# Cross-attention with residual, then a ternary-weight feed-forward block, over batches

A Trainium2 kernel in raw Bass, and a series of changes to it. Each change is traced through the code, then its result is given.

The first block loops over batches: each batch of `x` is normalised and projected, and scores come from half-precision parts stacked in `stack`, with the negated row maxima in its last two rows. The second block loops over tiles of 128 rows and runs the quantised feed-forward, using `g`, `gn`, `y2_p` and `res`, and adds the residual back from `out`. Five instruction streams (sync, Pool, vector, scalar, tensor) run skewed steps, so a step handles several batches at different stages. Most working buffers have two slots chosen by step parity, and a few have four. Within a block, counting semaphores order the engines, with thresholds mostly computed from the batch or tile index.

## The inputs

The reference program's inputs, by name, type and shape:

~~~text
x: float32 [64, 256, 256]
ctx_768: float32 [64, 120, 192]
L0_xattn_Wq: float32 [256, 256]
L0_xattn_Wk: float32 [192, 256]
L0_xattn_Wv: float32 [192, 256]
L0_xattn_Wo: float32 [256, 256]
L0_xattn_bo: float32 [256]
L0_ffn_ln1_g: float32 [256]
L0_ffn_ln1_b: float32 [256]
L0_ffn_w1: float32 [1024, 256]
L0_ffn_b1: float32 [1024]
L0_ffn_ln2_g: float32 [1024]
L0_ffn_ln2_b: float32 [1024]
L0_ffn_w2: float32 [256, 1024]
L0_ffn_b2: float32 [256]
~~~

## The kernel

This version passes the check below. Parts that the changes do not touch are left out, as marked.

~~~python
from contextlib import ExitStack
import numpy as np
import concourse.bass as bass
from concourse import mybir
P = 128
ALU = mybir.AluOpType
ACT = mybir.ActivationFunctionType
AX = mybir.AxisListType
F32 = mybir.dt.float32
F16 = mybir.dt.float16
BF16 = mybir.dt.bfloat16
HEADS = 8
LN_EPS = 1e-5
QMAX = 127.0
CLIP = 1e-5
MAGIC = 12582912.0
def live(b, n):
    return not isinstance(b, int) or 0 <= b < n
def after(eng, sem, count):
    if not (isinstance(count, int) and count <= 0):
        eng.wait_ge(sem, count)
def steps(eng, first, last, skew_first, skew_last, body, unroll=2, aside={}):
    skew_last -= (skew_last - skew_first) % unroll
    for i in range(first, skew_first):
        body(i, i % unroll)
        if i in aside:
            aside[i]()
    with eng.Fori(skew_first, skew_last - unroll + 1, unroll) as i:
        for n in range(unroll):
            body(i + n, n)
    for i in range(skew_last, last):
        body(i, i % unroll)
        if i in aside:
            aside[i]()
def xattn_ffn(nc, x, ctx_kv, wq, wk, wv, wo, bo, ln1_g, ln1_b, w1, b1, ln2_g, ln2_b, w2, b2, out):
    NB, ROWS, D = x.shape
    _, KV, DC = ctx_kv.shape
    F = w1.shape[0]
    T = ROWS // P
    C = D // P
    CP = DC // 2
    FC = F // P
    HD = D // HEADS
    HC = HEADS // C
    SCALE = float(HD) ** -0.5
    TERMS = 3 * HD
    STACK = TERMS + 2
    NBIAS = 6
    with ExitStack() as ctx:
        def sb(name, shape, dt=F32, scope=ctx):
            return scope.enter_context(nc.sbuf_tensor(name, shape, dt))
        def sem(name):
            return ctx.enter_context(nc.semaphore(name))
        banks = ctx.enter_context(nc.psum_tensor("banks", [P, 8, 512], F32))
# ... lines 55 to 61 left out
        SR = 32 // (C * T)
# ... lines 63 to 135 left out
        nmt_done = sem("nmt_done")
        nm_stacked = [sem(f"nm_stacked{p}") for p in range(2)]
        sc_ps = sem("sc_ps")
        probs_done = sem("probs_done")
        aggr_done = sem("aggr_done")
        ov_ps = sem("ov_ps")
# ... lines 142 to 154 left out
        bias_kept = sem("bias_kept")
        split_chain = sem("split_chain")
        bias_done = sem("bias_done")
        hq_done = sem("hq_done")
        xr_loaded = [sem(f"xr_loaded{p}") for p in range(2)]
        x1_stored = [sem(f"x1_stored{p}") for p in range(2)]
        xr_done = sem("xr_done")
        h_centred = sem("h_centred")
        hq_cast = sem("hq_cast")
        res_loaded = [sem(f"res_loaded{p}") for p in range(2)]
        xt_p = bank[0].rearrange("p (c n) -> p c n", c=C)
        y_p = bank[0].rearrange("p (t n) -> p t n", t=T)
        q_p = bank[1].rearrange("p (c n) -> p c n", c=C)
        ctxt_p = bank[2][0:CP, 0:2 * KV].rearrange("p (c n) -> p c n", c=2)
        v_p = bank[2][0:KV, 512 - D:512]
        k_p = bank[3][:, 0:C * KV].rearrange("p (c n) -> p c n", c=C)
        s_p = pair_a
        nmt_p = pair_a[0:2 * HEADS, 0, 0:ROWS // 2].bitcast(F16)
        sc_p = pair_b
        o_p = pair_b[:, 0, :].rearrange("p (c n) -> p c n", c=C)
# ... lines 175 to 188 left out
        v_sb = sb("v_sb", [KV, 2, D], scope=attn_mem)
        stack = sb("stack", [STACK, 2, 2, HC, C, ROWS], F16, scope=attn_mem)
        neg_max = sb("neg_max", [P, 2, T, HEADS], scope=attn_mem)
        nm_part = sb("nm_part", [P, 2, T, 2 * HEADS], F16, scope=attn_mem)
        nm_t = sb("nm_t", [2 * HEADS, 2, ROWS], F16, scope=attn_mem)
        probs = sb("probs", [KV, 2, HEADS, ROWS], scope=attn_mem)
# ... lines 195 to 216 left out
        def left(b):
            return min(b, NB) if isinstance(b, int) else b
        N_CONST = 6 + C * T
        with nc.Block() as block:
            @block.sync
            def _(sp):
                for dst, src in (
                    (wk_sb[:, :, :], wk.rearrange("(c p) n -> p c n", p=CP)),
                    (wq_sb[:, :, :], wq.rearrange("(c p) n -> p c n", p=P)),
                    (wv_sb[:, :, :], wv.rearrange("(c p) n -> p c n", p=CP)),
                    (wo_sb[:, :, :], wo.rearrange("(c p) n -> p c n", p=P)),
                    (bo_bc[:, :], bo.rearrange("(a n) -> a n", a=1).to_broadcast([P, D])),
                ):
                    sp.dma_start(dst, src).then_inc(s_load, 16)
                def load_ffn_weights():
                    for dst, src in (
                        (w1_raw[:, :, :], w1.rearrange("(c p) n -> p c n", p=P)),
                        (w2_raw[:, :, :], w2.rearrange("(c p) n -> p c n", p=P)),
                        (b1_row[:, :], b1.rearrange("(a n) -> a n", a=1)),
                    ):
                        sp.dma_start(dst, src).then_inc(w_load, 16)
                    for dst, src in ((g1_bc, ln1_g), (b1n_bc, ln1_b), (b2_bc, b2)):
                        n = src.shape[0]
                        sp.dma_start(dst[:, :], src.rearrange("(a n) -> a n", a=1).to_broadcast([P, n])).then_inc(rows_load, 16)
                def place_bias():
                    sp.wait_ge(s_b1, 4)
                    for n, part in enumerate((0, 1, 2, 0, 1, 0)):
                        sp.dma_start(bias_mov[n:n + 1, :], b1_part[0:1, part, :]).then_inc(bias_load, 16)
                aside = {-4: load_ffn_weights, 3: place_bias}
                def restack(b, p):
                    sp.wait_ge(qlo_done, b + 1)
                    for n, (q, k) in enumerate(((0, 2), (1, 2), (0, 3))):
                        for j in range(HC):
                            sp.dma_start(stack[HD * n:HD * n + HD, p, :, j, :, :],
                                         parts[HD * j:HD * j + HD, p, q:k + 1:k - q, :, :]).then_inc(stacked[p], 16)
                def step(i, n):
                    p = n % 2
                    b = i - 2
                    if live(b, NB):
                        sp.wait_ge(h_centred, b + 1)
                        sp.dma_start(out[b].rearrange("(t p) n -> p t n", p=P), xr[:, p, :, :]).then_inc(x1_stored[p], 16)
                    if live(i, NB):
                        after(sp, x1_stored[p], (i - p) * 8)
                        sp.dma_start(xr[:, p, :, :], x[i].rearrange("(t p) n -> p t n", p=P)).then_inc(xr_loaded[p], 16)
                    if live(i + 2, NB):
                        restack(i + 2, p)
                    b = i + 4
                    if live(b, NB):
                        after(sp, ctxt_ps, b - 1)
                        sp.dma_start(ctx_in[:, p, :], ctx_kv[b]).then_inc(ctx_loaded[p], 16)
                sp.wait_ge(stack_ready, 4)
                steps(sp, A0, A1, L0, L1, step, 4, aside)
                for p in range(2):
                    sp.wait_ge(x1_stored[p], NB * 8)
                sp.wait_ge(bias_load, 16 * NBIAS)
            @block.gpsimd
            def _(pool):
# ... lines 274 to 298 left out
                def mean_weight():
                    pool.wait_ge(s_prep, 6)
                aside = {-5: identities, -3: spreading, 1: mean_weight}
                def load(b, p):
                    after(pool, xn_done, b - 1)
                    pool.dma_start(x_in[:, p, :, :], x[b].rearrange("(t p) n -> p t n", p=P)).then_inc(x_loaded[p], 16)
                def step(i, n):
                    p, q = n % 2, 1 - n % 2
                    b = i - 1
                    if live(b, NB):
                        pool.wait_ge(xr_loaded[q], (b - q) * 8 + 16)
                        for t in range(T):
                            last = pool.tensor_tensor(xr[:, q, t, :], xr[:, q, t, :], bo_bc[:, :], ALU.add)
                        last.then_inc(xr_done, 1)
                    if live(i + 5, NB):
                        load(i + 5, 1 - p)
                    b = i + 4
                    if live(b, NB):
                        pool.wait_ge(stats_done, b + 1)
                        pool.tensor_tensor(x_r[:, p, :], x_ve[:, p, :], neg_half[:, 0:T], ALU.pow).then_inc(pool_chain, 1)
                        after(pool, xt_ps, b - 1)
                        pool.wait_ge(pool_chain, b + 1)
                    c = i - 3
                    if live(c, NB):
                        after(pool, bias_kept, c - 1)
                        pool.wait_ge(h_scales, c + 1)
                        pool.tensor_tensor(h_qs[:, q, :], h_inv[:, q, :], q_max[:, :], ALU.mult)
                        pool.tensor_tensor(h_a[:, q, :], h_inv[:, q, :], inv_dq1[:, 0:1].to_broadcast([P, T]), ALU.mult).then_inc(split_chain, 1)
                    if live(b, NB):
                        for t in range(T):
                            last = pool.tensor_scalar(xn[:, p, t, :], x_in[:, p, t, :], x_nm[:, p, t:t + 1],
                                                      x_r[:, p, t:t + 1], ALU.add, ALU.mult)
                        last.then_inc(xn_done, 1)
                    b = i - 3
                    if live(b, NB):
                        pool.wait_ge(split_chain, b * 5 + 1)
                        pool.tensor_tensor(bias_p[:, q, :, 0:3], h_a[:, q, :].unsqueeze(2).to_broadcast([P, T, 3]),
                                           ones[:, 0:3 * T].rearrange("p (t n) -> p t n", t=T), ALU.mult).then_inc(split_chain, 1)
                        for t in range(T):
                            last = pool.tensor_scalar(h[:, q, t, :], h[:, q, t, :], h_qs[:, q, t:t + 1], MAGIC,
                                                      ALU.mult, ALU.add)
                        last.then_inc(hq_done, 1)
                        pool.wait_ge(split_chain, b * 5 + 2)
                        pool.tensor_tensor(h_res[:, q, :], h_a[:, q, :], bias_p[:, q, :, 0], ALU.subtract).then_inc(split_chain, 1)
                        pool.wait_ge(split_chain, b * 5 + 3)
                        pool.tensor_tensor(bias_p[:, q, :, 3:5], h_res[:, q, :].unsqueeze(2).to_broadcast([P, T, 2]),
                                           ones[:, 0:2 * T].rearrange("p (t n) -> p t n", t=T), ALU.mult).then_inc(split_chain, 1)
                        pool.wait_ge(split_chain, b * 5 + 4)
                        pool.tensor_tensor(h_res2[:, q, :], h_res[:, q, :], bias_p[:, q, :, 3], ALU.subtract).then_inc(split_chain, 1)
                        pool.wait_ge(split_chain, b * 5 + 5)
                        pool.tensor_tensor(bias_p[:, q, :, 5], h_res2[:, q, :], ones[:, 0:T], ALU.mult).then_inc(bias_done, 1)
                    b = i - 1
                    if live(b, NB):
                        pool.wait_ge(x1_norm, b + 1)
                        pool.tensor_tensor(f_r1[:, q, :], f_ve[:, q, :], neg_half[:, 0:T], ALU.pow).then_inc(f_chain, 1)
                        pool.wait_ge(f_chain, b * 6 + 1)
                        pool.tensor_tensor(f_sq[:, q, :], f_r1[:, q, :], f_r1[:, q, :], ALU.mult).then_inc(f_chain, 1)
                        pool.wait_ge(f_chain, b * 6 + 2)
                        pool.tensor_tensor(f_v2[:, q, :], f_sq[:, q, :], f_mv[:, q, :, 1], ALU.mult).then_inc(f_chain, 1)
                        pool.wait_ge(f_chain, b * 6 + 3)
                        pool.tensor_tensor(f_e2[:, q, :], f_v2[:, q, :], eps_t[:, :], ALU.add).then_inc(f_chain, 1)
                        pool.wait_ge(f_chain, b * 6 + 4)
                        pool.tensor_tensor(f_r2[:, q, :], f_e2[:, q, :], neg_half[:, 0:T], ALU.pow).then_inc(f_chain, 1)
                        pool.wait_ge(f_chain, b * 6 + 5)
                        pool.tensor_tensor(f_r[:, q, :], f_r1[:, q, :], f_r2[:, q, :], ALU.mult).then_inc(f_chain, 1)
                steps(pool, A0, A1, L0, L1, step, 4, aside)
            @block.vector
            def _(dve):
# ... lines 367 to 371 left out
                def fixed_rows():
                    for p in range(2):
                        dve.memset(stack[:, p, 1, :, :, :], 1.0).then_inc(stack_ready, 1)
                        dve.memset(parts[:, p, 2:4, :, KV:ROWS], 0.0).then_inc(stack_ready, 1)
                def magnitudes():
                    dve.wait_ge(w_load, 16 * 3)
                    for m, w in enumerate((w1_raw, w2_raw)):
                        dve.tensor_reduce(w_abs[:, m:m + 1], w[:, :, :], AX.XY, ALU.add,
                                          apply_absolute_value=True).then_inc(s_prep, 1)
                def ternary(m, w, wt):
                    dve.tensor_scalar(w[:, :, :], w[:, :, :], w_inv[:, m:m + 1], MAGIC, ALU.mult, ALU.add).then_inc(s_prep, 1)
                    dve.wait_ge(s_prep, 7 + 3 * m)
                    dve.tensor_scalar(w[:, :, :], w[:, :, :], MAGIC, 1.0, ALU.subtract, ALU.min).then_inc(s_prep, 1)
                    dve.wait_ge(s_prep, 8 + 3 * m)
                    dve.tensor_scalar(wt[:, :, :], w[:, :, :], -1.0, None, ALU.max).then_inc(s_prep, 1)
                def mean_magnitude():
                    rows()
                    dve.wait_ge(s_wtr, 1)
                    dve.tensor_scalar(w_mean[:, :], pair_b[:, 0, 0:2], 1.0 / (F * D), CLIP, ALU.mult, ALU.max).then_inc(s_prep, 1)
                    dve.wait_ge(s_prep, 3)
                    dve.reciprocal(w_inv[:, :], w_mean[:, :]).then_inc(s_prep, 1)
                    dve.tensor_scalar(dq_w[:, :], w_mean[:, :], 1.0 / QMAX, None, ALU.mult).then_inc(s_prep, 1)
                    dve.wait_ge(s_prep, 5)
                    dve.tensor_scalar(inv_dq1[:, :], w_inv[:, 0:1], QMAX, None, ALU.mult).then_inc(s_prep, 1)
                def first_weight():
                    ternary(0, w1_raw, w1_q)
                def second_weight():
                    ternary(1, w2_raw, w2_q)
                def rows():
                    dve.wait_ge(rows_load, 16 * 3)
                    dve.wait_ge(s_const, N_CONST)
                def split_bias():
                    dve.tensor_copy(b1_part[:, 0, :], b1_row[:, :]).then_inc(s_b1, 1)
                    dve.wait_ge(s_b1, 1)
                    dve.tensor_tensor(b1_res[:, :], b1_row[:, :], b1_part[:, 0, :], ALU.subtract).then_inc(s_b1, 1)
                    dve.wait_ge(s_b1, 2)
                    dve.tensor_copy(b1_part[:, 1, :], b1_res[:, :]).then_inc(s_b1, 1)
                    dve.wait_ge(s_b1, 3)
                    dve.tensor_tensor(b1_part[:, 2, :], b1_res[:, :], b1_part[:, 1, :], ALU.subtract).then_inc(s_b1, 1)
                aside = {-5: fixed_rows, -2: magnitudes, -1: mean_magnitude, 0: first_weight, 1: second_weight, 2: split_bias}
                def step(i, n):
                    p, q = n % 2, 1 - n % 2
                    def negated_max(b, q, t):
                        dve.wait_ge(max_ps, b * T + t + 1)
                        dve.tensor_reduce(neg_max[:, q, t, :].rearrange("p (h g) -> p g h", g=C),
                                          s_p[:, :, 0:HC * KV].rearrange("p g (h k) -> p g h k", h=HC),
                                          AX.X, ALU.max, negate=True).then_inc(max_done, 1)
# ... lines 419 to 443 left out
                    if live(b, NB):
                        dve.wait_ge(aggr_done, b + 1)
                        dve.tensor_scalar(x_nm[:, p, :], x_mv[:, p, :, 0], -1.0, None, ALU.mult)
                        dve.tensor_scalar(x_ve[:, p, :], x_mv[:, p, :, 1], LN_EPS, None, ALU.add).then_inc(stats_done, 1)
                    c = i - 2
                    if live(c, NB):
# ... lines 450 to 466 left out
                    if live(b, NB):
                        negated_max(b, q, 1)
                        after(dve, nmt_ps, b - 1)
                        dve.wait_ge(max_done, b * T + T)
                        dve.tensor_copy(nm_part[:, q, :, 0:HEADS], neg_max[:, q, :, :]).then_inc(nm_done, 1)
                        dve.wait_ge(nm_done, b * 2 + 1)
                        dve.tensor_tensor(nm_part[:, q, :, HEADS:2 * HEADS], neg_max[:, q, :, :],
                                          nm_part[:, q, :, 0:HEADS], ALU.subtract).then_inc(nm_done, 1)
                    if live(i, NB):
                        dve.wait_ge(o_ps, i + 1)
# ... lines 477 to 484 left out
                    if live(i, NB):
# ... lines 486 to 488 left out
                        dve.wait_ge(spread_ps, i + 1)
                        dve.tensor_tensor(o_t[:, p, :, :], spread_p, o_t[:, p, :, :], ALU.mult).then_inc(on_done, 1)
                    if live(b, NB):
                        if not live(i, NB):
# ... lines 493 to 500 left out
                    if live(b, NB):
                        dve.wait_ge(x1_chain, b + 1)
                        dve.tensor_scalar(f_ve[:, q, :], f_mv[:, q, :, 1], LN_EPS, None, ALU.add).then_inc(x1_norm, 1)
                    if live(c, NB):
                        dve.wait_ge(h_chain, c * 3 + 2)
# ... lines 506 to 514 left out
                    if live(b, NB):
                        dve.wait_ge(bias_done, b + 1)
                        dve.tensor_tensor(bias_row[:, b, :, :], bias_p[:, q, :, :],
                                          ones[:, 0:T * NBIAS].rearrange("p (t n) -> p t n", t=T), ALU.mult).then_inc(bias_kept, 1)
                    if live(c, NB):
                        dve.wait_ge(h_chain, c * 3 + 3)
# ... lines 521 to 524 left out
            def _(act):
                def place_weights():
                    for n in range(1, C + 3):
                        act.wait_ge(s_wtr, n + 1)
                        t = (w1_t[:, n - 1, :] if n <= C else
                             w2_t[:, 4 * (n - C - 1):4 * (n - C), :].rearrange("p f n -> p (f n)"))
                        act.activation(t, pair_b[:, n % 2, :].bitcast(BF16), ACT.Copy).then_inc(s_wcp, 1)
                aside = {NB: place_weights}
                def exps(b, p, units):
                    for u in units:
                        if u == 0:
                            after(act, o_ps, b - 1)
                        act.wait_ge(sc_ps, b * 4 + u + 1)
                        act.activation(probs[:, p, 2 * u:2 * u + 2, :],
                                       sc_p[0:KV, u % 2, :].rearrange("p (h n) -> p h n", h=2),
                                       ACT.Exp, scale=SCALE).then_inc(probs_done, 1)
                def step(i, n):
                    p, q = n % 2, 1 - n % 2
                    b = i + 2
                    if live(b, NB):
                        after(act, stacked[p], (b - p) * 96)
                        act.wait_ge(k_ps, b + 1)
                        act.activation(parts[:, p, 2, :, 0:KV], k_p, ACT.Copy).then_inc(khi_done, 1)
                        act.wait_ge(q_ps, b + 1)
                        act.activation(parts[:, p, 0, :, :], q_p, ACT.Copy).then_inc(qhi_done, 1)
                    if live(i, NB):
                        exps(i, p, (0, 1, 2, 3))
                    if live(i, NB):
                        after(act, y_ps, i - 1)
                        act.wait_ge(ov_ps, i + 1)
                        act.activation(o_t[:, p, :, :], o_p, ACT.Copy).then_inc(ot_done, 1)
                    b = i + 3
                    if live(b, NB):
                        act.wait_ge(ctxt_ps, b + 1)
                        act.activation(ctx_t[:, q, :, :], ctxt_p, ACT.Copy).then_inc(ctxt_done, 1)
                        act.wait_ge(xt_ps, b + 1)
                        act.activation(xt[:, q, :, :], xt_p, ACT.Copy).then_inc(xt_done, 1)
                    b = i + 2
                    if live(b, NB):
                        act.wait_ge(v_ps, b + 1)
                        act.activation(v_sb[:, p, :], v_p, ACT.Copy).then_inc(v_done, 1)
                    b = i + 1
                    if live(b, NB):
                        after(act, sc_ps, 4 * (b - 1))
                        after(act, nm_stacked[q], (b - q) * 16)
                        act.wait_ge(nmt_ps, b + 1)
                        act.activation(nm_t[:, q, :], nmt_p, ACT.Copy).then_inc(nmt_done, 1)
                        act.wait_ge(nmt_done, b + 1)
                        for n in range(2):
                            r = TERMS + n
                            act.dma_start(stack[r:r + 1, q, 0, :, :, :],
                                          nm_t[n * HEADS:(n + 1) * HEADS, q, :]).then_inc(nm_stacked[q], 16)
                    b = i - 3
                    if live(b, NB):
                        act.wait_ge(hq_done, b + 1)
                        act.activation(hq[:, b, :, :], h[:, q, :, :], ACT.Copy, bias=-MAGIC).then_inc(hq_cast, 1)
                steps(act, A0, A1, L0, L1, step, 4, aside)
            @block.tensor
            def _(pe):
                def scores(b, p, units):
                    for u in units:
                        if u == 0:
                            pe.wait_ge(nm_stacked[p], (b - p) * 16 + 32)
                            after(pe, ot_done, b)
                        after(pe, probs_done, b * 4 + u - 1)
                        for n in range(2):
                            h = 2 * u + n
                            last = pe.matmul(sc_p[0:KV, u % 2, n * ROWS:(n + 1) * ROWS],
                                             stack[:, p, 1, h % HC, h // HC, 0:KV], stack[:, p, 0, h % HC, h // HC, :],
                                             start=True, stop=True)
                        last.then_inc(sc_ps, 1)
                def maxima(b, p, t):
                    if t == 0:
                        after(pe, nmt_done, b)
                        pe.wait_ge(stacked[p], (b - p) * 96 + 192)
                    after(pe, max_done, b * T + t)
                    for h in range(HEADS):
                        last = pe.matmul(s_p[:, h // HC, (h % HC) * KV:(h % HC + 1) * KV],
                                         stack[0:TERMS, p, 0, h % HC, h // HC, t * P:(t + 1) * P],
                                         stack[0:TERMS, p, 1, h % HC, h // HC, 0:KV], start=True, stop=True)
                    last.then_inc(max_ps, 1)
                pe.wait_ge(s_id, 6)
                pe.wait_ge(s_load, 16 * 5)
                def sum_magnitudes():
                    pe.wait_ge(s_prep, 2)
                    pe.wait_ge(s_const, N_CONST)
                    pe.matmul(pair_b[:, 0, 0:2], ones[:, :], w_abs[:, :], start=True, stop=True).then_inc(s_wtr, 1)
                def turn_first():
                    pe.wait_ge(s_prep, 9)
                    for c in range(C):
                        for f in range(FC):
                            mm = pe.transpose(pair_b[:, (c + 1) % 2, 64 * f:64 * f + 64].bitcast(BF16),
                                              w1_q[:, f, c * P:(c + 1) * P], ident_b[:, :])
                        mm.then_inc(s_wtr, 1)
                def turn_second():
                    pe.wait_ge(s_prep, 12)
                    for g in range(2):
                        n = C + 1 + g
                        pe.wait_ge(s_wcp, n - 2)
                        for f in range(4):
                            for c in range(C):
                                o = 64 * (2 * f + c)
                                mm = pe.transpose(pair_b[:, n % 2, o:o + 64].bitcast(BF16),
                                                  w2_q[:, c, (4 * g + f) * P:(4 * g + f + 1) * P], ident_b[:, :])
                        mm.then_inc(s_wtr, 1)
                def last_constants():
                    pe.wait_ge(stack_ready, 4)
                    pe.wait_ge(s_spread, 1 + C * T * HC)
                def before_scores():
                    sum_magnitudes()
                    last_constants()
                    pe.wait_ge(s_prep, 3)
                def turn_weights():
                    turn_first()
                    turn_second()
                aside = {-1: before_scores, NB: turn_weights}
                def step(i, n):
                    p, q = n % 2, 1 - n % 2
                    def project(t):
                        if t == 0:
                            after(pe, xt_done, left(i + 3))
                            pe.wait_ge(on_done, i)
                        for c in range(C):
                            last = pe.matmul(y_p[:, t, :], o_t[:, q, c, t * P:(t + 1) * P],
                                             wo_sb[:, c, :], start=(c == 0), stop=(c == C - 1))
                        if t == T - 1:
                            last.then_inc(y_ps, 1)
                    def query(b, m):
                        if m == 0:
                            after(pe, qlo_done, b)
                            pe.wait_ge(xt_done, b + 1)
                        for c in range(C):
                            last = pe.matmul(q_p[:, m, :], wq_sb[:, c, m * P:(m + 1) * P],
                                             xt[:, q, c, :], start=(c == 0), stop=(c == C - 1))
                        if m == C - 1:
                            last.then_inc(q_ps, 1)
# ... lines 661 to 663 left out
                        scores(i, p, (0, 1))
                    if live(i - 1, NB):
                        project(1)
                    if live(i, NB):
                        scores(i, p, (2, 3))
                    if live(i + 1, NB):
                        maxima(i + 1, q, 0)
                    if live(i, NB):
                        pe.wait_ge(v_done, i + 1)
                        pe.wait_ge(probs_done, i * 4 + 4)
                        for c in range(C):
                            for j in range(HC):
                                h = HC * c + j
                                last = pe.matmul(o_p[32 * j:32 * j + 32, c, :], v_sb[:, p, h * HD:(h + 1) * HD],
                                                 probs[:, p, h, :], start=True, stop=True, skip_group_check=True)
                        last.then_inc(ov_ps, 1)
                        for c in range(C):
                            for t in range(T):
                                for j in range(HC):
                                    last = pe.matmul(sum_p[32 * j:32 * j + 32, :], sum_sel[0:KV, c * T + t, :],
                                                     probs[:, p, HC * c + j, t * P:(t + 1) * P],
# ... lines 685 to 739 left out
        NT = NB * T
# ... lines 741 to 750 left out
        g_ve = sb("g_ve", [P, 2])
        g_r = sb("g_r", [P, 2])
        gn = sb("gn", [P, 4, F])
        g_max = sb("g_max", [P, 2])
        g_clip = sb("g_clip", [P, 2])
        g_inv = sb("g_inv", [P, 2])
        g_qs = sb("g_qs", [P, 2])
        g_dq = sb("g_dq", [P, 4])
        g_t = sb("g_t", [P, 2, FC, P], BF16)
        res = sb("res", [P, 2, D])
        gains_loaded = sem("gains_loaded")
        ht_ps = sem("ht_ps")
        ht_done = sem("ht_done")
        u_ps = sem("u_ps")
        gelu_done = sem("gelu_done")
        gnm_done = sem("gnm_done")
        ssq_done = sem("ssq_done")
        gr_chain = sem("gr_chain")
        gr_done = sem("gr_done")
        g_centred = sem("g_centred")
        g_chain = sem("g_chain")
        g_scales = sem("g_scales")
        gdq_done = sem("gdq_done")
        gqs_done = sem("gqs_done")
        gq_done = sem("gq_done")
        res_done = sem("res_done")
        gt_ps = sem("gt_ps")
        gt_done = sem("gt_done")
        y2_ps = sem("y2_ps")
        out_done = sem("out_done")
        stored = [sem(f"stored{p}") for p in range(2)]
        gt_p = banks[:, 0:2, :].rearrange("p g (f n) -> p (g f) n", n=P)
        y2_p = bank[2][:, 0:D]
        ht_p = bank[3][:, 0:C * P // 2].bitcast(BF16).rearrange("p (c n) -> p c n", c=C)
        biast_p = bank[3][0:NBIAS, 512 - P:512]
        u_p = [pair_a.rearrange("p a n -> p (a n)"), pair_b.rearrange("p a n -> p (a n)")]
        out_rows = out.rearrange("b (t p) n -> (b t) p n", p=P)
        A0, A1, L0, L1 = -4, NT + 3, 8, NT - 4
        with nc.Block() as block:
            @block.sync
            def _(sp):
                for dst, src in ((g2_bc, ln2_g), (b2n_bc, ln2_b)):
                    sp.dma_start(dst[:, :], src.rearrange("(a n) -> a n", a=1).to_broadcast([P, F])).then_inc(gains_loaded, 16)
                def step(j, n):
                    q = 1 - n % 2
                    if live(j - 3, NT):
                        sp.wait_ge(out_done, j - 2)
                        sp.dma_start(out_rows[j - 3], res[:, q, :]).then_inc(stored[q], 16)
                    b = j - 1
                    if live(b, NT):
                        after(sp, stored[q], (b - q) * 8)
                        sp.dma_start(res[:, q, :], out_rows[b]).then_inc(res_loaded[q], 16)
                steps(sp, A0, A1, L0, L1, step, 8)
                for p in range(2):
                    sp.wait_ge(stored[p], NT * 8)
            @block.gpsimd
            def _(pool):
                def step(j, n):
                    p, q = n % 2, 1 - n % 2
                    r = n % 4
                    b = j + 2
                    if live(b, NT):
                        after(pool, g_centred, b - 1)
                        pool.wait_ge(gelu_done, b + 1)
                        pool.tensor_tensor(g_nm[:, p:p + 1], g_sum[:, p:p + 1], neg_inv_f[:, 0:1], ALU.mult).then_inc(gnm_done, 1)
                    if live(b, NT):
                        after(pool, g_chain, j * 3 + 1)
                        pool.wait_ge(ssq_done, b + 1)
                        pool.tensor_tensor(g_var[:, p:p + 1], g_ssq[:, p:p + 1], inv_f3[:, 0:1], ALU.mult).then_inc(gr_chain, 1)
                        pool.wait_ge(gr_chain, b * 2 + 1)
                        pool.tensor_tensor(g_ve[:, p:p + 1], g_var[:, p:p + 1], eps_t[:, 0:1], ALU.add).then_inc(gr_chain, 1)
                        pool.wait_ge(gr_chain, b * 2 + 2)
                        pool.tensor_tensor(g_r[:, p:p + 1], g_ve[:, p:p + 1], neg_half[:, 0:1], ALU.pow).then_inc(gr_done, 1)
                    b = j - 2
                    if live(b, NT):
                        pool.wait_ge(res_loaded[p], (b - p) * 8 + 16)
                        pool.tensor_tensor(res[:, p, :], res[:, p, :], b2_bc[:, :], ALU.add).then_inc(res_done, 1)
                    if live(j, NT):
                        pool.wait_ge(g_scales, j + 1)
                        pool.tensor_tensor(g_qs[:, p:p + 1], g_inv[:, p:p + 1], q_max[:, 0:1], ALU.mult).then_inc(gqs_done, 1)
                        pool.wait_ge(gqs_done, j + 1)
                        pool.tensor_tensor(g_dq[:, r:r + 1], g_clip[:, p:p + 1], dq_w[:, 1:2], ALU.mult).then_inc(gdq_done, 1)
                        pool.tensor_scalar(gn[:, r, :], gn[:, r, :], g_qs[:, p:p + 1], MAGIC,
                                           ALU.mult, ALU.add).then_inc(gq_done, 1)
                steps(pool, A0, A1, L0, L1, step, 8)
            @block.vector
            def _(dve):
                dve.wait_ge(gains_loaded, 32)
                def step(j, n):
                    p, q = n % 2, 1 - n % 2
                    r, r1 = n % 4, (n + 1) % 4
                    if live(j, NT):
                        dve.wait_ge(g_centred, j + 1)
                        dve.wait_ge(gr_done, j + 1)
                        dve.scalar_tensor_tensor(out=gn[:, r, :], in0=gn[:, r, :], scalar=g_r[:, p:p + 1],
                                                 in1=b2n_bc[:, :], op0=ALU.mult, op1=ALU.add).then_inc(g_chain, 1)
                    if live(j - 3, NT):
                        dve.wait_ge(res_done, j - 2)
                        dve.wait_ge(gdq_done, j - 2)
                        dve.wait_ge(y2_ps, j - 2)
                        dve.scalar_tensor_tensor(out=res[:, q, :], in0=y2_p, scalar=g_dq[:, r1:r1 + 1],
                                                 in1=res[:, q, :], op0=ALU.mult, op1=ALU.add).then_inc(out_done, 1)
                    if live(j, NT):
                        dve.wait_ge(g_chain, j * 3 + 1)
                        dve.tensor_reduce(g_max[:, p:p + 1], gn[:, r, :], AX.X, ALU.max,
                                          apply_absolute_value=True).then_inc(g_chain, 1)
                    if live(j + 1, NT):
                        after(dve, gt_ps, j - 2)
                        dve.wait_ge(gnm_done, j + 2)
                        dve.scalar_tensor_tensor(out=gn[:, r1, :], in0=g[:, q, :], scalar=g_nm[:, q:q + 1],
                                                 in1=g2_bc[:, :], op0=ALU.add, op1=ALU.mult).then_inc(g_centred, 1)
                    if live(j, NT):
                        dve.wait_ge(g_chain, j * 3 + 2)
                        dve.tensor_scalar(g_clip[:, p:p + 1], g_max[:, p:p + 1], CLIP, None, ALU.max).then_inc(g_chain, 1)
                        dve.wait_ge(g_chain, j * 3 + 3)
                        dve.reciprocal(g_inv[:, p:p + 1], g_clip[:, p:p + 1]).then_inc(g_scales, 1)
                steps(dve, A0, A1, L0, L1, step, 8)
            @block.scalar
            def _(act):
                def step(j, n):
                    p, q = n % 2, 1 - n % 2
                    b = j + 2
                    if live(b, NT):
                        after(act, g_centred, b - 1)
                        act.wait_ge(u_ps, b + 1)
                        act.activation(g[:, p, :], u_p[p], ACT.Gelu, scale=h_dq_rows[:, b, :],
                                       accum_out=g_sum[:, p:p + 1]).then_inc(gelu_done, 1)
                    b = j - 2
                    if live(b, NT):
                        act.wait_ge(gt_ps, b + 1)
                        after(act, y2_ps, b - 1)
                        act.activation(g_t[:, p, :, :], gt_p, ACT.Copy, bias=-MAGIC).then_inc(gt_done, 1)
                    b = j + 2
                    if live(b, NT):
                        act.wait_ge(gelu_done, b + 1)
                        after(act, gr_chain, (b - 2) * 2 + 1)
                        act.activation(g_dev[:, p, :], g[:, p, :], ACT.Square, scale=-float(F),
                                       bias=g_sum[:, p:p + 1], accum_out=g_ssq[:, p:p + 1]).then_inc(ssq_done, 1)
                    b = j + 4
                    if live(b, NT):
                        act.wait_ge(ht_ps, b + 1)
                        after(act, u_ps, b - 1)
                        act.activation(h_t[:, p, :, :], ht_p, ACT.Copy)
                        act.activation(bias_st[:, p, :], biast_p, ACT.Copy).then_inc(ht_done, 1)
                steps(act, A0, A1, L0, L1, step, 8)
            @block.tensor
            def _(pe):
                def step(j, n):
                    p, q = n % 2, 1 - n % 2
                    r2 = (n - 2) % 4
                    b = j - 2
                    if live(b, NT):
                        pe.wait_ge(gq_done, b + 1)
                        after(pe, gt_done, b)
                        for f in range(FC):
                            last = pe.transpose(gt_p[:, f, :], gn[:, r2, f * P:(f + 1) * P], ident[:, :])
                        last.then_inc(gt_ps, 1)
                    b = j + 4
                    if live(b, NT):
                        after(pe, ht_done, b)
                        for c in range(C):
                            pe.transpose(ht_p[:, c, :], hq_rows[:, b, c * P:(c + 1) * P], ident_b[:, :])
                        pe.matmul(biast_p, bias_rows[:, b, :], ident_b[:, :], start=True, stop=True).then_inc(ht_ps, 1)
                    b = j + 3
                    if live(b, NT):
                        pe.wait_ge(ht_done, b + 1)
                        after(pe, gelu_done, b - 1)
                        for n in range(F // 512):
                            cols = slice(n * 512, (n + 1) * 512)
                            for c in range(C):
                                pe.matmul(u_p[q][:, cols], h_t[:, q, c, :], w1_t[:, c, cols],
                                          start=(c == 0), stop=False)
                            last = pe.matmul(u_p[q][:, cols], bias_st[:, q, :], bias_mov[:, cols],
                                             start=False, stop=True)
                        last.then_inc(u_ps, 1)
                    b = j - 2
                    if live(b, NT):
                        pe.wait_ge(gt_done, b + 1)
                        after(pe, out_done, b)
                        for f in range(FC):
                            last = pe.matmul(y2_p, g_t[:, p, f, :], w2_t[:, f, :],
                                             start=(f == 0), stop=(f == FC - 1))
                        last.then_inc(y2_ps, 1)
                steps(pe, A0, A1, L0, L1, step, 8)
INS = ["x", "ctx_768", "L0_xattn_Wq", "L0_xattn_Wk", "L0_xattn_Wv", "L0_xattn_Wo", "L0_xattn_bo",
       "L0_ffn_ln1_g", "L0_ffn_ln1_b", "L0_ffn_w1", "L0_ffn_b1", "L0_ffn_ln2_g", "L0_ffn_ln2_b",
       "L0_ffn_w2", "L0_ffn_b2"]
def kernel(**inputs):
# ... lines 939 to 942 left out
    for name in INS:
        a = np.ascontiguousarray(inputs[name])
        arrays[f"in_{name}"] = a
        args.append(nc.dram_tensor(f"in_{name}", a.shape, mybir.dt.from_np(a.dtype), kind="ExternalInput").ap())
    out = nc.dram_tensor("out", inputs["x"].shape, F32, kind="ExternalOutput").ap()
# ... lines 948 to 951 left out
~~~

## The check

Each version is built for the chip and then run in the instruction-level simulator with its race detector on. The run must end, and the outputs must be finite and agree with the reference within bounds. A version can fail by a data race (a PSUM bank conflict among them), a semaphore race, a deadlock, NaN or inf, wrong values, a read of memory that it has not written, or a refusal by the build. The simulator fills memory that was never written with NaN and refuses most reads of bytes that still belong to an earlier tile.

## Change 1, to the kernel above

~~~diff
--- before.py
+++ after.py
@@ -255,11 +255,11 @@
                     if live(b, NB):
                         sp.wait_ge(h_centred, b + 1)
                         sp.dma_start(out[b].rearrange("(t p) n -> p t n", p=P), xr[:, p, :, :]).then_inc(x1_stored[p], 16)
+                    if live(i + 2, NB):
+                        restack(i + 2, p)
                     if live(i, NB):
                         after(sp, x1_stored[p], (i - p) * 8)
                         sp.dma_start(xr[:, p, :, :], x[i].rearrange("(t p) n -> p t n", p=P)).then_inc(xr_loaded[p], 16)
-                    if live(i + 2, NB):
-                        restack(i + 2, p)
                     b = i + 4
                     if live(b, NB):
                         after(sp, ctxt_ps, b - 1)
@@ -566,14 +566,11 @@
                     b = i + 1
                     if live(b, NB):
                         after(act, sc_ps, 4 * (b - 1))
-                        after(act, nm_stacked[q], (b - q) * 16)
+                        after(act, nm_stacked[q], (b - q) * 8)
                         act.wait_ge(nmt_ps, b + 1)
                         act.activation(nm_t[:, q, :], nmt_p, ACT.Copy).then_inc(nmt_done, 1)
                         act.wait_ge(nmt_done, b + 1)
-                        for n in range(2):
-                            r = TERMS + n
-                            act.dma_start(stack[r:r + 1, q, 0, :, :, :],
-                                          nm_t[n * HEADS:(n + 1) * HEADS, q, :]).then_inc(nm_stacked[q], 16)
+                        act.dma_start(stack[TERMS:STACK, q, 0, :, :, :], nm_t[:, q, :]).then_inc(nm_stacked[q], 16)
                     b = i - 3
                     if live(b, NB):
                         act.wait_ge(hq_done, b + 1)
@@ -584,7 +581,7 @@
                 def scores(b, p, units):
                     for u in units:
                         if u == 0:
-                            pe.wait_ge(nm_stacked[p], (b - p) * 16 + 32)
+                            pe.wait_ge(nm_stacked[p], (b - p) * 8 + 16)
                             after(pe, ot_done, b)
                         after(pe, probs_done, b * 4 + u - 1)
                         for n in range(2):
@@ -670,8 +667,8 @@
                         maxima(i + 1, q, 0)
                     if live(i, NB):
                         pe.wait_ge(v_done, i + 1)
-                        pe.wait_ge(probs_done, i * 4 + 4)
                         for c in range(C):
+                            pe.wait_ge(probs_done, i * 4 + 3 + c)
                             for j in range(HC):
                                 h = HC * c + j
                                 last = pe.matmul(o_p[32 * j:32 * j + 32, c, :], v_sb[:, p, h * HD:(h + 1) * HD],
@@ -757,6 +754,7 @@
         g_qs = sb("g_qs", [P, 2])
         g_dq = sb("g_dq", [P, 4])
         g_t = sb("g_t", [P, 2, FC, P], BF16)
+        y2 = sb("y2", [P, 2, D])
         res = sb("res", [P, 2, D])
         gains_loaded = sem("gains_loaded")
         ht_ps = sem("ht_ps")
@@ -777,6 +775,7 @@
         gt_ps = sem("gt_ps")
         gt_done = sem("gt_done")
         y2_ps = sem("y2_ps")
+        y2_done = sem("y2_done")
         out_done = sem("out_done")
         stored = [sem(f"stored{p}") for p in range(2)]
         gt_p = banks[:, 0:2, :].rearrange("p g (f n) -> p (g f) n", n=P)
@@ -821,6 +820,11 @@
                         pool.tensor_tensor(g_ve[:, p:p + 1], g_var[:, p:p + 1], eps_t[:, 0:1], ALU.add).then_inc(gr_chain, 1)
                         pool.wait_ge(gr_chain, b * 2 + 2)
                         pool.tensor_tensor(g_r[:, p:p + 1], g_ve[:, p:p + 1], neg_half[:, 0:1], ALU.pow).then_inc(gr_done, 1)
+                    b = j - 3
+                    if live(b, NT):
+                        pool.wait_ge(y2_done, b + 1)
+                        pool.wait_ge(res_done, b + 1)
+                        pool.tensor_tensor(res[:, q, :], res[:, q, :], y2[:, q, :], ALU.add).then_inc(out_done, 1)
                     b = j - 2
                     if live(b, NT):
                         pool.wait_ge(res_loaded[p], (b - p) * 8 + 16)
@@ -844,12 +848,6 @@
                         dve.wait_ge(gr_done, j + 1)
                         dve.scalar_tensor_tensor(out=gn[:, r, :], in0=gn[:, r, :], scalar=g_r[:, p:p + 1],
                                                  in1=b2n_bc[:, :], op0=ALU.mult, op1=ALU.add).then_inc(g_chain, 1)
-                    if live(j - 3, NT):
-                        dve.wait_ge(res_done, j - 2)
-                        dve.wait_ge(gdq_done, j - 2)
-                        dve.wait_ge(y2_ps, j - 2)
-                        dve.scalar_tensor_tensor(out=res[:, q, :], in0=y2_p, scalar=g_dq[:, r1:r1 + 1],
-                                                 in1=res[:, q, :], op0=ALU.mult, op1=ALU.add).then_inc(out_done, 1)
                     if live(j, NT):
                         dve.wait_ge(g_chain, j * 3 + 1)
                         dve.tensor_reduce(g_max[:, p:p + 1], gn[:, r, :], AX.X, ALU.max,
@@ -869,12 +867,19 @@
             def _(act):
                 def step(j, n):
                     p, q = n % 2, 1 - n % 2
+                    r1 = (n + 1) % 4
                     b = j + 2
                     if live(b, NT):
                         after(act, g_centred, b - 1)
                         act.wait_ge(u_ps, b + 1)
                         act.activation(g[:, p, :], u_p[p], ACT.Gelu, scale=h_dq_rows[:, b, :],
                                        accum_out=g_sum[:, p:p + 1]).then_inc(gelu_done, 1)
+                    b = j - 3
+                    if live(b, NT):
+                        act.wait_ge(y2_ps, b + 1)
+                        act.wait_ge(gdq_done, b + 1)
+                        after(act, out_done, b - 1)
+                        act.activation(y2[:, q, :], y2_p, ACT.Copy, scale=g_dq[:, r1:r1 + 1]).then_inc(y2_done, 1)
                     b = j - 2
                     if live(b, NT):
                         act.wait_ge(gt_ps, b + 1)
@@ -926,7 +931,7 @@
                     b = j - 2
                     if live(b, NT):
                         pe.wait_ge(gt_done, b + 1)
-                        after(pe, out_done, b)
+                        after(pe, y2_done, b)
                         for f in range(FC):
                             last = pe.matmul(y2_p, g_t[:, p, f, :], w2_t[:, f, :],
                                              start=(f == 0), stop=(f == FC - 1))
~~~

The change issues `restack` before the `xr` load, merges the two `nm_t` DMAs, splits the `probs_done` wait by `c`, and replaces the vector engine's `res` update with a scalar-engine copy into `y2` and a Pool add. Two things are to be checked: whether one DMA fills both `stack` rows under the new `nm_stacked` counts, and whether `g_clip` is rewritten only after Pool's read two steps earlier.

`nm_t[:, q, :]` has 16 rows, and `stack[TERMS:STACK, q, 0, :, :, :]` has two rows of HC * C = 8 times ROWS elements, so eight `nm_t` rows land in each. The DMA adds 16 and slot p serves every second batch: earlier batches leave `(b - p) * 8`, and `scores` awaits 16 more. Both rows are covered.

At step j the vector engine rewrites the slot of `g_clip` that Pool's `g_dq` product read in step j - 2. Before the rewrite, `dve.wait_ge(gnm_done, j + 2)` is met in Pool's step j - 1, past the read, but it stands under `if live(j + 1, NT)`. At j = NT - 1 it is skipped, and the diff deletes `dve.wait_ge(res_done, j - 2)`, also met in Pool's step j - 1.

There remain `dve.wait_ge(gr_done, j + 1)` and the `gnm_done` wait of step NT - 2. Both are signalled in Pool's step NT - 3, ahead of its `g_dq` product, so the last `g_clip` write races with that read. The `reciprocal` into `g_inv` has the same gap against `g_qs`, but it comes after the `g_clip` write.

Verdict: it fails with a data race.

Result: the version failed with a data race.

~~~text
RaceCondition: Single-core race (core 0)
WRITE(g_clip) without proper synchronization with prior op READ(g_clip) which is Pool instruction #2513, but this WRITE is only synchronized with Pool instructions through #2509.
Prior Instruction I-5543 :  PL TensorTensor wait:S[gqs_done]>=126 out=[dt.float32@g_dq_set+1:[[4, 128], [1, 1]]] in=[dt.float32@g_clip_set+1:[[2, 128], [1, 1]], dt.float32@dq_w_set+1:[[2, 128], [1, 1]]] op=AluOpType.mult  update:S[gdq_done]++1
[cut]
~~~

## Change 2, to the kernel above

This one passes the check and is taken as given; a later change starts from it.

~~~diff
--- before.py
+++ after.py
@@ -255,11 +255,11 @@
                     if live(b, NB):
                         sp.wait_ge(h_centred, b + 1)
                         sp.dma_start(out[b].rearrange("(t p) n -> p t n", p=P), xr[:, p, :, :]).then_inc(x1_stored[p], 16)
+                    if live(i + 2, NB):
+                        restack(i + 2, p)
                     if live(i, NB):
                         after(sp, x1_stored[p], (i - p) * 8)
                         sp.dma_start(xr[:, p, :, :], x[i].rearrange("(t p) n -> p t n", p=P)).then_inc(xr_loaded[p], 16)
-                    if live(i + 2, NB):
-                        restack(i + 2, p)
                     b = i + 4
                     if live(b, NB):
                         after(sp, ctxt_ps, b - 1)
@@ -566,14 +566,11 @@
                     b = i + 1
                     if live(b, NB):
                         after(act, sc_ps, 4 * (b - 1))
-                        after(act, nm_stacked[q], (b - q) * 16)
+                        after(act, nm_stacked[q], (b - q) * 8)
                         act.wait_ge(nmt_ps, b + 1)
                         act.activation(nm_t[:, q, :], nmt_p, ACT.Copy).then_inc(nmt_done, 1)
                         act.wait_ge(nmt_done, b + 1)
-                        for n in range(2):
-                            r = TERMS + n
-                            act.dma_start(stack[r:r + 1, q, 0, :, :, :],
-                                          nm_t[n * HEADS:(n + 1) * HEADS, q, :]).then_inc(nm_stacked[q], 16)
+                        act.dma_start(stack[TERMS:STACK, q, 0, :, :, :], nm_t[:, q, :]).then_inc(nm_stacked[q], 16)
                     b = i - 3
                     if live(b, NB):
                         act.wait_ge(hq_done, b + 1)
@@ -584,7 +581,7 @@
                 def scores(b, p, units):
                     for u in units:
                         if u == 0:
-                            pe.wait_ge(nm_stacked[p], (b - p) * 16 + 32)
+                            pe.wait_ge(nm_stacked[p], (b - p) * 8 + 16)
                             after(pe, ot_done, b)
                         after(pe, probs_done, b * 4 + u - 1)
                         for n in range(2):
@@ -670,8 +667,8 @@
                         maxima(i + 1, q, 0)
                     if live(i, NB):
                         pe.wait_ge(v_done, i + 1)
-                        pe.wait_ge(probs_done, i * 4 + 4)
                         for c in range(C):
+                            pe.wait_ge(probs_done, i * 4 + 3 + c)
                             for j in range(HC):
                                 h = HC * c + j
                                 last = pe.matmul(o_p[32 * j:32 * j + 32, c, :], v_sb[:, p, h * HD:(h + 1) * HD],
@@ -777,6 +774,7 @@
         gt_ps = sem("gt_ps")
         gt_done = sem("gt_done")
         y2_ps = sem("y2_ps")
+        y2_done = sem("y2_done")
         out_done = sem("out_done")
         stored = [sem(f"stored{p}") for p in range(2)]
         gt_p = banks[:, 0:2, :].rearrange("p g (f n) -> p (g f) n", n=P)
~~~

## Change 3, to the kernel above

~~~diff
--- before.py
+++ after.py
@@ -670,8 +670,8 @@
                         maxima(i + 1, q, 0)
                     if live(i, NB):
                         pe.wait_ge(v_done, i + 1)
-                        pe.wait_ge(probs_done, i * 4 + 4)
                         for c in range(C):
+                            pe.wait_ge(probs_done, i * 4 + 3 + c)
                             for j in range(HC):
                                 h = HC * c + j
                                 last = pe.matmul(o_p[32 * j:32 * j + 32, c, :], v_sb[:, p, h * HD:(h + 1) * HD],
~~~

The change moves the tensor engine's `probs_done` wait into the loop over `c`, where it asks for `i * 4 + 3 + c` in place of `i * 4 + 4`. Two things are to be checked: whether all `probs` heads read for each `c` are written at that count, and whether the exponentials have finished reading the `sc_p` bank that `o_p` overwrites.

The `o_p` matmul sends HD columns of `v_sb` to 32 partitions, so HD = 32, D = 256, C = 2 and HC = 4. `exps` writes two heads per unit, `probs[:, p, 2 * u:2 * u + 2, :]`, and adds one to `probs_done` per unit, four per batch; the scalar engine's queue is strict FIFO. At c = 0 the wait is 4i + 3, so units 0, 1 and 2 are done and heads 0 to 5 are written, while the matmuls read heads 0 to 3. At c = 1 the wait is 4i + 4 and heads 4 to 7 are all written. The `sum_p` matmuls come later on the same queue, behind that second wait.

`o_p` is `pair_b[:, 0, :]`, and `sc_p[0:KV, u % 2, :]` places units 0 and 2 there. The count 4i + 3 includes unit 2, the last reader of that bank, so the first `o_p` write follows it. Unit 3 may still be running, but it reads `pair_b[:, 1, :]`, another bank that `o_p` does not touch. Both conditions hold for each c.

Verdict: it passes the check.

Result: the version passed the check.

## Change 4, on top of change 2

~~~diff
--- before.py
+++ after.py
@@ -161,7 +161,6 @@
         xr_done = sem("xr_done")
         h_centred = sem("h_centred")
         hq_cast = sem("hq_cast")
-        res_loaded = [sem(f"res_loaded{p}") for p in range(2)]
         xt_p = bank[0].rearrange("p (c n) -> p c n", c=C)
         y_p = bank[0].rearrange("p (t n) -> p t n", t=T)
         q_p = bank[1].rearrange("p (c n) -> p c n", c=C)
@@ -754,7 +753,9 @@
         g_qs = sb("g_qs", [P, 2])
         g_dq = sb("g_dq", [P, 4])
         g_t = sb("g_t", [P, 2, FC, P], BF16)
-        res = sb("res", [P, 2, D])
+        y2 = sb("y2", [P, 2, D])
+        RB = 4
+        res = sb("res", [P, RB, D])
         gains_loaded = sem("gains_loaded")
         ht_ps = sem("ht_ps")
         ht_done = sem("ht_done")
@@ -776,7 +777,8 @@
         y2_ps = sem("y2_ps")
         y2_done = sem("y2_done")
         out_done = sem("out_done")
-        stored = [sem(f"stored{p}") for p in range(2)]
+        res_loaded = [sem(f"res_loaded{p}") for p in range(RB)]
+        stored = [sem(f"stored{p}") for p in range(RB)]
         gt_p = banks[:, 0:2, :].rearrange("p g (f n) -> p (g f) n", n=P)
         y2_p = bank[2][:, 0:D]
         ht_p = bank[3][:, 0:C * P // 2].bitcast(BF16).rearrange("p (c n) -> p c n", c=C)
@@ -790,22 +792,22 @@
                 for dst, src in ((g2_bc, ln2_g), (b2n_bc, ln2_b)):
                     sp.dma_start(dst[:, :], src.rearrange("(a n) -> a n", a=1).to_broadcast([P, F])).then_inc(gains_loaded, 16)
                 def step(j, n):
-                    q = 1 - n % 2
-                    if live(j - 3, NT):
-                        sp.wait_ge(out_done, j - 2)
-                        sp.dma_start(out_rows[j - 3], res[:, q, :]).then_inc(stored[q], 16)
-                    b = j - 1
-                    if live(b, NT):
-                        after(sp, stored[q], (b - q) * 8)
-                        sp.dma_start(res[:, q, :], out_rows[b]).then_inc(res_loaded[q], 16)
+                    b, r = j - 3, (n + 1) % RB
+                    if live(b, NT):
+                        sp.wait_ge(out_done, b + 1)
+                        sp.dma_start(out_rows[b], res[:, r, :]).then_inc(stored[r], 16)
+                    b, r = j, n % RB
+                    if live(b, NT):
+                        after(sp, stored[r], (b - r) * (16 // RB))
+                        sp.dma_start(res[:, r, :], out_rows[b]).then_inc(res_loaded[r], 16)
                 steps(sp, A0, A1, L0, L1, step, 8)
-                for p in range(2):
-                    sp.wait_ge(stored[p], NT * 8)
+                for r in range(RB):
+                    sp.wait_ge(stored[r], NT * 16 // RB)
             @block.gpsimd
             def _(pool):
                 def step(j, n):
                     p, q = n % 2, 1 - n % 2
-                    r = n % 4
+                    r, r1, r2 = n % 4, (n + 1) % 4, (n + 2) % 4
                     b = j + 2
                     if live(b, NT):
                         after(pool, g_centred, b - 1)
@@ -819,10 +821,15 @@
                         pool.tensor_tensor(g_ve[:, p:p + 1], g_var[:, p:p + 1], eps_t[:, 0:1], ALU.add).then_inc(gr_chain, 1)
                         pool.wait_ge(gr_chain, b * 2 + 2)
                         pool.tensor_tensor(g_r[:, p:p + 1], g_ve[:, p:p + 1], neg_half[:, 0:1], ALU.pow).then_inc(gr_done, 1)
+                    b = j - 3
+                    if live(b, NT):
+                        pool.wait_ge(y2_done, b + 1)
+                        pool.wait_ge(res_done, b + 1)
+                        pool.tensor_tensor(res[:, r1, :], res[:, r1, :], y2[:, q, :], ALU.add).then_inc(out_done, 1)
                     b = j - 2
                     if live(b, NT):
-                        pool.wait_ge(res_loaded[p], (b - p) * 8 + 16)
-                        pool.tensor_tensor(res[:, p, :], res[:, p, :], b2_bc[:, :], ALU.add).then_inc(res_done, 1)
+                        pool.wait_ge(res_loaded[r2], (b - r2) * (16 // RB) + 16)
+                        pool.tensor_tensor(res[:, r2, :], res[:, r2, :], b2_bc[:, :], ALU.add).then_inc(res_done, 1)
                     if live(j, NT):
                         pool.wait_ge(g_scales, j + 1)
                         pool.tensor_tensor(g_qs[:, p:p + 1], g_inv[:, p:p + 1], q_max[:, 0:1], ALU.mult).then_inc(gqs_done, 1)
@@ -858,6 +865,7 @@
                         dve.scalar_tensor_tensor(out=gn[:, r1, :], in0=g[:, q, :], scalar=g_nm[:, q:q + 1],
                                                  in1=g2_bc[:, :], op0=ALU.add, op1=ALU.mult).then_inc(g_centred, 1)
                     if live(j, NT):
+                        after(dve, gdq_done, j - 1)
                         dve.wait_ge(g_chain, j * 3 + 2)
                         dve.tensor_scalar(g_clip[:, p:p + 1], g_max[:, p:p + 1], CLIP, None, ALU.max).then_inc(g_chain, 1)
                         dve.wait_ge(g_chain, j * 3 + 3)
@@ -867,12 +875,19 @@
             def _(act):
                 def step(j, n):
                     p, q = n % 2, 1 - n % 2
+                    r1 = (n + 1) % 4
                     b = j + 2
                     if live(b, NT):
                         after(act, g_centred, b - 1)
                         act.wait_ge(u_ps, b + 1)
                         act.activation(g[:, p, :], u_p[p], ACT.Gelu, scale=h_dq_rows[:, b, :],
                                        accum_out=g_sum[:, p:p + 1]).then_inc(gelu_done, 1)
+                    b = j - 3
+                    if live(b, NT):
+                        act.wait_ge(y2_ps, b + 1)
+                        act.wait_ge(gdq_done, b + 1)
+                        after(act, out_done, b - 1)
+                        act.activation(y2[:, q, :], y2_p, ACT.Copy, scale=g_dq[:, r1:r1 + 1]).then_inc(y2_done, 1)
                     b = j - 2
                     if live(b, NT):
                         act.wait_ge(gt_ps, b + 1)
@@ -924,7 +939,7 @@
                     b = j - 2
                     if live(b, NT):
                         pe.wait_ge(gt_done, b + 1)
-                        after(pe, out_done, b)
+                        after(pe, y2_done, b)
                         for f in range(FC):
                             last = pe.matmul(y2_p, g_t[:, p, f, :], w2_t[:, f, :],
                                              start=(f == 0), stop=(f == FC - 1))
~~~

The change gives `res` four slots with their own semaphores, loads each row a step earlier, adds a scaled scalar-engine copy of `y2_p` into `y2` with a Pool add, and adds a `gdq_done` wait. Two things are to be checked: whether each `res` slot's indices and counts agree across engines, and whether `g_clip` and `g_inv` are rewritten only after Pool has read them.

Sync and Pool agree on four slots: loading tile b uses slot b % 4 after `(b - r) * (16 // RB)`, which is 16 for each earlier tile of the slot, and Pool's `r2` and `r1` name tiles j - 2 and j - 3. The vector block under `if live(j - 3, NT)` is untouched: it still writes `res[:, q, :]`, a parity slot, and adds to `out_done`, which Pool's new add also increments.

For `g_clip` and `g_inv`, `after(dve, gdq_done, j - 1)` covers Pool's `g_dq` product of tile j - 2, which itself awaits that tile's `g_qs`. Both rewrites follow the reads.

The untouched block also reads `y2_p`, in bank 2, and so does the scalar engine's new copy. For tile 0 both await `y2_ps` and `gdq_done` at 1; neither awaits the other, and `after(act, out_done, b - 1)` is skipped. The scalar engine's `g_centred` wait in step 3 reaches only the vector engine's step 2. The Trainium skill's page "PSUM — Partial Sum Buffer" counts reads of one bank and quadrant by two engines at once as a collision. The doubled `out_done` comes later, since Pool's add awaits `y2_done`.

Verdict: it fails with a data race.

Result: the version failed with a data race.

~~~text
PsumBankConflict: PSUM bank conflict (core 0): Activation READ(banks) and the earlier DVE READ(banks) both use PSUM bank 2, partitions 0-31, and nothing orders them: the earlier instruction is DVE instruction #1964 and engine Activation is only synchronized with DVE instructions through #1960. Two engines may not access one 2048-byte PSUM bank within the same 32-partition quadrant at the same time, reads included and whether or not their bytes overlap (here partitions 0-127 on DVE and 0-127 on Activation): the bank is one single-ported RAM per partition and the hardware does not arbitrate. On trn2 the NEFF runs to completion and NRT reports TRAINIUM_NC_ERROR_TYPE_PSUM_COLLISION (NRT_EXEC_COMPLETED_WITH_ERR, code 1004), a colliding read can return corrupted data and a colliding Activation or DVE write is mostly dropped; measured for every pairing of a PE write, an Activation read or write and a DVE read or write in one block, clean across quadrants and across banks. Order the two with a semaphore wait, or put them on different banks. (neuron-cc's scheduler fences such pairs, in a pass concourse does not run; Tile serializes the accesses to each PSUM bank.)
[cut]
~~~
